# A change to a kernel

A Trainium2 kernel in raw Bass. Each change is traced through the code before it is run; then its result is given, and at the end why.

## The inputs

From the reference program:

~~~python
kernel_name = 'mk_hybrid_d1_jaxref_r8_07c625'
~~~

The reference program's inputs, by name, type and shape:

~~~text
L0_attn_a_x: float32 [16, 256, 128]
L0_attn_a_wq: float32 [128, 128]
L0_attn_a_wk: float32 [128, 128]
L0_attn_a_wv: float32 [128, 128]
L0_attn_b_w_q: float32 [16, 64, 128]
L0_attn_b_w_k: float32 [16, 64, 128]
L0_attn_b_w_v: float32 [16, 64, 128]
L0_attn_b_w_o: float32 [1024, 128]
L0_ffn_W1: float32 [8, 128, 512]
L0_ffn_b1: float32 [8, 512]
L0_ffn_W2: float32 [8, 512, 128]
L0_ffn_b2: float32 [8, 128]
L0_ffn_Wr: float32 [128, 8]
L0_ffn_br: float32 [8]
~~~

## The kernel

This version passes the check below. Parts that the changes do not touch are left out, as marked.

~~~python
from contextlib import ExitStack
import numpy as np
import concourse.bass as bass
from concourse import mybir
F32 = mybir.dt.float32
F32R = mybir.dt.float32r
BF16 = mybir.dt.bfloat16
I32 = mybir.dt.int32
ALU = mybir.AluOpType
ACT = mybir.ActivationFunctionType
AX = mybir.AxisListType
P = 128
NB, M, D = 16, 256, 128
TPB = M // P
NT = NB * TPB
H, DK = 16, 64
NPAIR = H // 2
E, F = 8, 512
FC = F // P
GROUPS = 2
GB = NB // GROUPS
GT = GB * TPB
NJ = GT + E - 1
NL = GROUPS * NJ
DI = D + 1
NONE = GT * P
W1W = F + FC
W2W = FC * D + D
RING = 4
EPS = 1e-5
SCALE_B = float(1.0 / np.sqrt(np.float32(DK)))
MASKED, HIGHEST = -3.0e38, 3.4e38
LENT = 20
XCHUNKS = ((0, 4), (4, NJ))
C_ID, C_UP, C_ONE = 0, P, 2 * P
C_ZERO, C_MASK = 3 * P, 4 * P
C_E8 = 5 * P
C_SCAN = C_E8 + E
C_TILE = C_SCAN + E * GT
C_W = C_TILE + NJ * E
def one_pass(ap):
    return ap.bitcast(F32R)
def ds(i, n=1):
    return bass.ds(i, n)
def fixed(v):
    return isinstance(v, int)
def wait(eng, sem, value):
    if not fixed(value) or value > 0:
        eng.wait_ge(sem, value)
def peeled(body, first, last, n=2):
    for s in range(first, last):
        body(s, s % n)
QUADS = NPAIR // 2
S_BANKS, T_BANK, QK_BANK, OUT_BANK, V_BANK = (0, 1, 2, 3), 4, 5, 6, 7
ONCE_BANK = S_BANKS[1]
def by_halves(ap):
    return ap.rearrange("p (t w h c) -> p t w h c", t=TPB, w=2, h=2)
def expert_steps(eng, step, first=0, beside=None):
    second, tail = NJ // RING * RING, NL // RING * RING
    peeled(step, first, 2 * RING, RING)
    peeled(step, 2 * RING, second, RING)
    peeled(step, second, second + RING, RING)
    peeled(step, second + RING, tail, RING)
    for s in range(tail, NL + 5):
        step(s, s % RING)
        if beside is not None and NL <= s < NL + 4:
            beside(s - NL)
def has(b, n=NB):
    return not fixed(b) or 0 <= b < n
def build(nc, ids, x, wqkv_a, rope, w_q, w_k, wv_b, w_o, W1, b1t, W2, b2, Wr, br, cst, out):
    ctx = ExitStack()
    with ctx:
        def sb(name, shape, dt=F32):
            return ctx.enter_context(nc.sbuf_tensor(name, shape, dt))
        def sem(name):
            return ctx.enter_context(nc.semaphore(name))
        xs_dram = [nc.dram_tensor(f"xs_dram{k}", [P * NJ, DI], F32, kind="Internal").ap() for k in range(4)]
        yt_dram = [nc.dram_tensor(f"yt_dram{k}", [NONE + P * NJ, D], F32, kind="Internal").ap() for k in range(4)]
        X = sb("X", [P, NT, D])
        idle = sb("idle", [P, 512], BF16)
        CST = sb("CST", [P, C_W])
# ... lines 82 to 85 left out
        WQKV = sb("WQKV", [P, 3 * D])
        ROPE = sb("ROPE", [P, 3, TPB, D // 2])
        WQKh, WQKl = (sb(n, [P, 2, H * DK]) for n in ("WQKh", "WQKl"))
        WVBh, WVBl = (sb(n, [P, H * DK]) for n in ("WVBh", "WVBl"))
        WO = sb("WO", [P, NPAIR, D])
        W1S = sb("W1S", [P, E, W1W])
        W2S = sb("W2S", [P, E, W2W])
        WRS = sb("WRS", [P, E])
        BRS = sb("BRS", [P, E])
        LN = {}
        for n in "AFB":
            LN[n] = {
                "stats": sb(f"stats{n}", [P, 2, TPB, 6]), "mv": sb(f"mv{n}", [P, 2, TPB, 2]),
                "var": sb(f"var{n}", [P, 2, TPB]), "rstd": sb(f"rstd{n}", [P, 2, TPB]),
                "out": LN["A"]["out"] if n == "B" else None if n == "F" else sb(f"ln{n}", [P, 2, TPB, D]),
                "s_stats": sem(f"ln{n}_stats"), "s_mv": sem(f"ln{n}_mv"), "s_var": sem(f"ln{n}_var"),
                "s_rstd": sem(f"ln{n}_rstd"), "s_out": sem(f"ln{n}_out"),
            }
        TOK = sb("TOK", [P, NT, DI])
        XY = sb("XY", [P, NL, DI])
# ... lines 106 to 113 left out
        va = sb("va", [P, 2, TPB, D + 1])
        nbF = sb("nbF", [P, 2, TPB])
        nba, ria = (sb(n, [P, 2, TPB]) for n in ("nba", "ria"))
        pa = lent[:, 0:2 * TPB * M].rearrange("p (a b m) -> p a b m", a=2, b=TPB)
        pTa = lent[:, 2 * TPB * M:4 * TPB * M].rearrange("p (a b m) -> p a b m", a=2, b=TPB)
# ... lines 119 to 124 left out
        WQKB = yT[:, 0].rearrange("p a m -> p (a m)").rearrange("p (a c) -> p a c", a=2)
        WVB = pb.rearrange("p a b -> p (a b)")[:, 0:H * DK]
# ... lines 127 to 130 left out
        LG = sb("LG", [P, NT, E])
        GATE = sb("GATE", [P, NT])
        IDS = sb("IDS", [P, NT + NJ], I32)
        POS = sb("POS", [P, NT], I32)
        TE = sb("TE", [P, NL], I32)
# ... lines 136 to 157 left out
        PS = ctx.enter_context(nc.psum_tensor("PS", [P, 8, 512], F32))
# ... lines 159 to 161 left out
        s_castb, s_zero, s_idle = sem("consts_cast"), sem("zeros_set"), sem("idle_set")
        (a_xT_ps, a_xT, a_qkv_ps, a_qks, a_sin, a_rot, a_rope, a_qkT_ps, a_qkT, a_v, a_scores, a_nb, a_exp, a_rinv, a_pT_ps, a_pT,
         a_out_ps, a_x) = (sem("a_" + n) for n in (
             "xT_ps", "xT", "qkv_ps", "qks", "sin", "rot", "rope", "qkT_ps", "qkT", "v", "scores", "nb", "exp", "rinv", "pT_ps",
             "pT", "out_ps", "x"))
        r_xT_ps, r_xT, r_lg_ps, r_lg = (sem("r_" + n) for n in ("xT_ps", "xT", "lg_ps", "lg"))
        s_nbF = sem("lnF_shift")
        r_step, r_exp, r_pre_ps = (sem("r_" + n) for n in ("step", "exp", "pre_ps"))
        scattered = [sem(f"scattered{k}") for k in range(4)]
        gathered = [sem(f"gathered{k}") for k in range(4)]
# ... lines 172 to 233 left out
        def _(pool):
# ... lines 235 to 238 left out
            pool.wait_ge(s_castb, 1)
            def rstd(ln, n, slot):
                pool.wait_ge(ln["s_var"], n + 1)
                nc.gpsimd.tensor_tensor(ln["rstd"][:, slot, :], ln["var"][:, slot, :], half[:, :],
                                        ALU.pow).then_inc(ln["s_rstd"], 1)
            def scatter(k, t):
                tile = GT * (k % GROUPS) + t
                nc.gpsimd.indirect_dma_start(
                    out=xs_dram[k], out_offset=bass.IndirectOffsetOnAxis(ap=POS[:, tile:tile + 1], axis=0),
                    in_=TOK[:, tile, :], in_offset=None).then_inc(scattered[k], 16)
            def before_scatters(k):
                pool.wait_ge(r_step, STEPS * (k + 1))
                pool.wait_ge(LN["F"]["s_out"], GB * (k + 1))
                pool.wait_ge(s_xs0, 64)
            def give_back(k):
                for j in range(NJ):
                    if k == 1 and j == LENT:
                        attn_b(0, 0)
                    tile = NJ * (k % GROUPS) + j
                    pool.wait_ge(f_y, NJ * k + j + 1)
                    nc.gpsimd.indirect_dma_start(
                        out=yt_dram[k],
                        out_offset=bass.IndirectOffsetOnAxis(ap=XY[:, tile, D:DI].bitcast(I32), axis=0),
                        in_=XY[:, tile, 0:D], in_offset=None).then_inc(
                            lent_returned if k == 1 and j < LENT else returned[k], 16)
            def attn_a(s, u):
                if has(s - 4):
                    rstd(LN["F"], s - 4, u)
                if has(s):
                    rstd(LN["A"], s, u)
                b = s - 1
                if has(b):
                    pool.wait_ge(a_qks, b + 1)
                    wait(pool, a_rope, b)
                    if fixed(b) and b == 0:
                        pool.wait_ge(s_wa, 32)
                    for h in range(2):
                        last = nc.gpsimd.tensor_tensor(by_halves(rot[:, 1, :])[:, :, :, h, :],
                                                       by_halves(qks)[:, :, :, 1 - h, :],
                                                       ROPE[:, 1 + h, :, None, :].to_broadcast([P, TPB, 2, D // 2]), ALU.mult)
                    last.then_inc(a_sin, 1)
            peeled(attn_a, 0, 8)
            peeled(attn_a, 8, ROUTE0_AT - 1)
            attn_a(ROUTE0_AT - 1, 0)
            for s in range(ROUTE0_AT, NB + 5):
                attn_a(s, s % 2)
                if s == ROUTE0_AT + 2:
                    before_scatters(0)
                t0 = sum(SCATTERS_A[:s - ROUTE0_AT])
                for t in range(t0, t0 + SCATTERS_A[s - ROUTE0_AT]):
                    scatter(0, t)
            before_scatters(1)
# ... lines 291 to 293 left out
            def attn_b(s, u, more=None):
                hb, fb, gb, v = s - 1, s - 2, s - 3, (u + 1) % 2
                for q in range(QUADS):
                    b, t = (hb, q - 1) if q >= 1 else (fb, QUADS - 1)
                    for i in range(4):
                        if has(b):
                            pool.wait_ge(b_rinv, b * H + (4 * t + i + 1))
                            pool.sem_inc(pool_waited)
                            nc.gpsimd.tensor_scalar(pb[:, i, 0:P], pb[:, i, 0:P], rib[:, i, 0:1], 1.0,
                                                    ALU.mult, ALU.mult)
                            nc.gpsimd.tensor_scalar(pb[:, i, P:3 * P], pb[:, i, P:3 * P],
                                                    rib[:, i, 1:2], 1.0, ALU.mult, ALU.mult).then_inc(b_p, 1)
                        if more is not None:
                            more(4 * q + i)
                    if q == 1 and has(s):
                        rstd(LN["B"], s, u)
                    if q == 3 and has(fb):
                        rstd(LN["F"], fb + NB, u)
            def scatter2(h):
                if h == 0:
                    before_scatters(2)
                scatter(2, h)
# ... lines 316 to 330 left out
        def _(act):
            def router_copy(n, slot, bank):
                act.wait_ge(r_xT_ps, n + 1)
                wait(act, r_lg_ps, n - 1)
                nc.scalar.copy(fT[:, slot, :], PS[:, bank, 0:M]).then_inc(r_xT, 1)
            def attn_a(s, u, beside=None):
                v = (u + 1) % 2
                b = s - 1
                if has(b):
                    act.wait_ge(a_xT_ps, b + 1)
                    wait(act, a_qkv_ps, b - 1)
                    nc.scalar.copy(xnT[:, v, :], PS[:, 4, 0:M]).then_inc(a_xT, 1)
# ... lines 343 to 351 left out
                if has(b):
                    act.wait_ge(a_qkT_ps, b + 1)
                    wait(act, a_scores, b)
                    nc.scalar.copy(qkT.rearrange("p w m -> p (w m)"), PS[:, 5, :]).then_inc(a_qkT, 1)
                b = s - 1
                if has(b):
# ... lines 358 to 360 left out
                    nc.scalar.copy(qks.rearrange("p (t c) -> p t c", t=TPB), PS[:, 0:TPB, 0:2 * D]).then_inc(a_qks, 1)
                if beside is not None:
                    beside()
                b = s - 4
                if has(b):
                    act.wait_ge(s_nbF, b + 1)
                    for i in range(TPB):
                        last = nc.scalar.activation(TOK[:, TPB * b + i, 0:D], X[:, ds(TPB * b + i), :], ACT.Identity,
                                                    bias=nbF[:, u, i:i + 1], scale=LN["F"]["rstd"][:, u, i:i + 1])
                    last.then_inc(LN["F"]["s_out"], 1)
                b = s - 2
                if has(b):
                    act.wait_ge(a_nb, b + 1)
                    wait(act, a_pT_ps, b - 1)
                    for i in range(TPB):
                        last = nc.scalar.activation(pa[:, u, i, :], PS[:, 2, i * M:(i + 1) * M], ACT.Exp,
                                                    bias=nba[:, u, i:i + 1])
                    last.then_inc(a_exp, 1)
                b = s - 1
                if has(b):
                    wait(act, a_out_ps, b - 1)
                    nc.scalar.copy(va[:, v, :, 0:D], PS[:, 0:TPB, 2 * D:3 * D]).then_inc(a_v, 1)
            def route(k):
                act.wait_ge(r_step, STEPS * k + SHIFT_STEP)
                nc.scalar.activation(r_ex[:, :, :], r_sh[:, :, :], ACT.Exp).then_inc(r_exp, 1)
            def experts(layer):
                n0 = NL * layer
                def ring(j):
                    return n0 if fixed(j) and j < 2 else n0 + (j - 1)
                def step(s, u):
                    w, v = u % 2, (u + 1) % 2
# ... lines 392 to 406 left out
            def first_quarter(i):
                attn_b(0, 0, i, i + 1)
            def weight_parts(q):
                if q == 0:
                    act.wait_ge(s_wb, 64)
                c = slice(q % 2 * 512, q % 2 * 512 + 512)
                nc.scalar.copy(one_pass(WQKh[:, q // 2, c]), WQKB[:, q // 2, c]).then_inc(b_wh, 1)
            def attn_b(s, u, q0=0, q1=QUADS):
                hb, fb, gb, v = s - 1, s - 2, s - 3, (u + 1) % 2
                def exp(b, hh):
                    cnt = b * H + hh
                    act.wait_ge(b_nb, cnt + 1)
                    wait(act, b_pT_ps, cnt - 3)
                    wait(act, b_rinv, cnt - 3)
                    r, bank = hh % 4, S_BANKS[hh % 4]
                    nc.scalar.activation(pb[:, r, 0:P], PS[:, bank, 0:P], ACT.Exp, bias=nbb[:, r, 0:1],
                                         scale=-1.0, accum_out=rsb[:, r, 0:1])
                    nc.scalar.activation(pb[:, r, P:3 * P], PS[:, bank, P:3 * P], ACT.Exp,
                                         bias=nbb[:, r, 1:2], scale=-1.0,
                                         accum_out=rsb[:, r, 1:2]).then_inc(b_exp, 1)
                def qk_copy(n, i):
                    act.wait_ge(b_qk_ps, n + 1)
                    wait(act, b_s_ps, n - 1)
                    nc.scalar.copy(qk[:, i, :, :].rearrange("p a m -> p (a m)"), PS[:, QK_BANK, :]).then_inc(b_qk, 1)
                def y_copy(b, pair, bank):
                    act.wait_ge(b_av, b * NPAIR + (pair + 1))
                    if pair == 0:
                        wait(act, b_out_ps, b - 1)
                    nc.scalar.copy(yT[:, v if b is hb else u, pair, :], PS[:, bank, 0:M]).then_inc(b_y, 1)
# ... lines 436 to 463 left out
            peeled(attn_a, 0, 8)
            peeled(attn_a, 8, ROUTE0_AT - 1)
            for s in range(ROUTE0_AT - 1, NB + 5):
                attn_a(s, s % 2, (lambda: route(0)) if s == ROUTE0_AT else None)
                if s >= NB + 1:
                    weight_parts(s - (NB + 1))
# ... lines 470 to 474 left out
            attn_b(ROUTE2_AT, 1, 0, 1)
            route(2)
            attn_b(ROUTE2_AT, 1, 1, QUADS)
            peeled(attn_b, 12, 16)
            peeled(attn_b, 16, 19)
            experts(1)
        @block.vector
        def _(dve):
            nc.vector.memset(va[:, :, :, D:D + 1], 1.0)
            nc.vector.memset(idle[:, :], 0.0).then_inc(s_idle, 1)
            dve.wait_ge(s_cst, 16)
            nc.vector.tensor_copy(upperb[:, :], CST[:, C_UP:C_UP + P])
            nc.vector.tensor_copy(onesb[:, :], CST[:, C_ONE:C_ONE + P])
            nc.vector.memset(half[:, :], -0.5).then_inc(s_castb, 1)
            def bn_stats(ln, n, tile, slot):
                dve.sem_inc(dve_waited)
                for i in range(TPB):
                    last = nc.vector.bn_stats(ln["stats"][:, slot, i, :], X[:, ds(tile + i), :])
                last.then_inc(ln["s_stats"], 1)
            def bn_aggr(ln, n, slot):
                dve.wait_ge(ln["s_stats"], n + 1)
                dve.sem_inc(dve_waited)
                for i in range(TPB):
                    last = nc.vector.bn_aggr(ln["mv"][:, slot, i, :], ln["stats"][:, slot, i, :])
                last.then_inc(ln["s_mv"], 1)
            def norm_var(ln, n, slot):
                dve.wait_ge(ln["s_mv"], n + 1)
                nc.vector.tensor_scalar(ln["var"][:, slot, :], ln["mv"][:, slot, :, 1], EPS, None,
                                        ALU.add).then_inc(ln["s_var"], 1)
            def norm_stats(ln, n, tile, slot):
                bn_stats(ln, n, tile, slot)
                bn_aggr(ln, n, slot)
                norm_var(ln, n, slot)
            def norm_apply(ln, n, tile, slot):
                dve.wait_ge(ln["s_rstd"], n + 1)
                for i in range(TPB):
                    to = TOK[:, tile + i, 0:D] if ln is LN["F"] else ln["out"][:, slot, i, :]
                    last = nc.vector.tensor_scalar(to, X[:, ds(tile + i), :],
                                                   ln["mv"][:, slot, i, 0:1], ln["rstd"][:, slot, i:i + 1],
                                                   ALU.subtract, ALU.mult)
                last.then_inc(ln["s_out"], 1)
            def logits(n, tile, bank):
                dve.wait_ge(r_lg_ps, n + 1)
                nc.vector.tensor_tensor(LG[:, ds(tile, TPB), :],
                                        PS[:, bank, M:M + TPB * E].rearrange("p (t e) -> p t e", t=TPB),
                                        BRS[:, None, :].to_broadcast([P, TPB, E]), ALU.add).then_inc(r_lg, 1)
            def attn_a(s, u, parts=()):
                v = (u + 1) % 2
                def part():
                    for _ in parts:
                        return
                if fixed(s) and s == 0:
                    dve.wait_ge(s_x0, 16)
                if fixed(s) and s == 2:
                    dve.wait_ge(s_x1, 16)
                f = s - 4
                if has(f):
                    dve.wait_ge(a_out_ps, f + 1)
                    out_ps = PS[:, 6, 0:TPB * DI].rearrange("p (t d) -> p t d", t=TPB)
                    nc.vector.reciprocal(ria[:, u, :], out_ps[:, :, D]).then_inc(a_rinv, 1)
                if has(s):
                    bn_stats(LN["A"], s, TPB * s, u)
                if has(f):
                    dve.wait_ge(a_rinv, f + 1)
                    for i in range(TPB):
                        last = nc.vector.scalar_tensor_tensor(
                            out=X[:, ds(TPB * f + i), :], in0=out_ps[:, i, 0:D], scalar=ria[:, u, i:i + 1],
                            in1=X[:, ds(TPB * f + i), :], op0=ALU.mult, op1=ALU.add)
                    last.then_inc(a_x, 1)
                    dve.wait_ge(a_x, f + 1)
                    bn_stats(LN["F"], f, TPB * f, u)
                part()
                if has(f):
                    bn_aggr(LN["F"], f, u)
                part()
                if has(s):
                    bn_aggr(LN["A"], s, u)
                part()
                if has(f):
                    wait(dve, LN["F"]["s_out"], f - 1)
                    norm_var(LN["F"], f, u)
                part()
                if has(s):
                    norm_var(LN["A"], s, u)
                part()
                if fixed(s) and s == 1:
                    norm_apply(LN["A"], s, TPB * s, u)
                b = s - 1
                if has(b):
                    dve.wait_ge(a_qks, b + 1)
                    if fixed(b) and b == 0:
                        dve.wait_ge(s_wa, 32)
                    wait(dve, a_rope, b)
                    nc.vector.tensor_tensor(rot[:, 0, :].rearrange("p (t g c) -> p t g c", t=TPB, g=4),
                                            qks.rearrange("p (t g c) -> p t g c", t=TPB, g=4),
                                            ROPE[:, 0, :, None, :].to_broadcast([P, TPB, 4, D // 2]),
                                            ALU.mult).then_inc(a_rot, 1)
                part()
                if has(f):
                    dve.wait_ge(LN["F"]["s_rstd"], f + 1)
                    nc.vector.scalar_tensor_tensor(out=nbF[:, u, :], in0=LN["F"]["mv"][:, u, :, 0], scalar=-1.0,
                                                   in1=LN["F"]["rstd"][:, u, :], op0=ALU.mult,
                                                   op1=ALU.mult).then_inc(s_nbF, 1)
                part()
                b = s - 2
                if has(b):
                    dve.wait_ge(a_scores, b + 1)
                    wait(dve, a_exp, b - 1)
                    nc.vector.reduce_max(nba[:, u, :], PS[:, 2, :].rearrange("p (t m) -> p t m", t=TPB),
                                         AX.X, negate=True).then_inc(a_nb, 1)
                part()
                b = s - 5
                if has(b):
                    if fixed(b) and b == 0:
                        dve.wait_ge(s_wr, 32)
                    logits(b, TPB * b, 7)
                part()
                if has(s) and not (fixed(s) and s == 1):
                    if not fixed(s) or s >= 2:
                        dve.wait_ge(a_xT_ps, s - 1)
                    norm_apply(LN["A"], s, TPB * s, u)
                part()
                b = s - 1
                if has(b):
                    dve.wait_ge(a_rot, b + 1)
                    dve.wait_ge(a_sin, b + 1)
                    wait(dve, a_qkT_ps, b)
                    nc.vector.tensor_tensor(qkn, rot[:, 0, :], rot[:, 1, :], ALU.add).then_inc(a_rope, 1)
                part()
            def route(k):
                g = k % GROUPS
                t0 = g * GT
                lg = LG[:, t0:t0 + GT, :]
                done = [STEPS * k]
                def then(ins):
                    done[0] += 1
                    ins.then_inc(r_step, 1)
                    yield
                    dve.wait_ge(r_step, done[0])
                def over_e(ap):
                    return ap.unsqueeze(2).to_broadcast([P, GT, E])
                dve.wait_ge(r_lg, GB * (k + 1))
                yield from then(nc.vector.reduce_max(r_mx[:, :], lg, AX.X))
                yield from then(nc.vector.tensor_tensor(r_sh[:, :, :], lg, over_e(r_mx[:, :]), ALU.subtract))
                yield from then(nc.vector.tensor_tensor(r_eq[:, :, :], lg, over_e(r_mx[:, :]), ALU.is_equal))
                e8 = CST[:, C_E8:C_E8 + E]
                yield from then(nc.vector.tensor_tensor(r_eq[:, :, :], r_eq[:, :, :], e8[:, None, :].to_broadcast([P, GT, E]),
                                             ALU.mult))
                yield from then(nc.vector.reduce_max(r_best[:, :], r_eq[:, :, :], AX.X))
                yield from then(nc.vector.tensor_tensor(r_hot[:, :, :].rearrange("p e t -> p t e"),
                                             e8[:, None, :].to_broadcast([P, GT, E]), over_e(r_best[:, :]),
                                             ALU.is_equal))
                dve.wait_ge(r_exp, k + 1)
                yield from then(nc.vector.reduce_sum(r_den[:, :], r_ex[:, :, :], AX.X))
                yield from then(nc.vector.reciprocal(GATE[:, t0:t0 + GT], r_den[:, :]))
                dve.wait_ge(r_pre_ps, k + 1)
                yield from then(nc.vector.tensor_copy(r_ps[:, :], PS[:, ROUTE_PLACES[k][0], ROUTE_PLACES[k][1]:ROUTE_PLACES[k][1] + 2 * E * GT]))
                assert done[0] == STEPS * k + READ_STEP
                pre = r_ps[:, 0:E * GT].rearrange("p (e t) -> p e t", e=E)
                tot = r_ps[:, E * GT:2 * E * GT]
                yield from then(nc.vector.tensor_tensor_scan(r_inc[:, :, :].rearrange("p e t -> p (e t)"),
                                                  CST[:, C_SCAN:C_SCAN + E * GT], tot, 0.0, ALU.mult, ALU.add))
                yield from then(nc.vector.tensor_tensor(r_exc[:, :, :].rearrange("p e t -> p (e t)"),
                                             r_inc[:, :, :].rearrange("p e t -> p (e t)"), tot, ALU.subtract))
                yield from then(nc.vector.tensor_scalar(r_cnt[:, :], r_inc[:, :, GT - 1], float(P - 1), None, ALU.add))
                yield from then(nc.vector.tensor_scalar(r_cnts[:, :], r_cnt[:, :], 7, None, ALU.logical_shift_right))
                yield from then(nc.vector.tensor_copy(r_nt[:, :], r_cnts[:, :]))
                yield from then(nc.vector.tensor_tensor_scan(r_cum[:, :], CST[:, C_ONE:C_ONE + E], r_nt[:, :], 0.0,
                                                  ALU.mult, ALU.add))
                yield from then(nc.vector.tensor_tensor(r_base[:, :], r_cum[:, :], r_nt[:, :], ALU.subtract))
                yield from then(nc.vector.scalar_tensor_tensor(
                    out=r_exc[:, :, :], in0=r_base[:, :].unsqueeze(2).to_broadcast([P, E, GT]), scalar=float(P),
                    in1=r_exc[:, :, :], op0=ALU.mult, op1=ALU.add))
                yield from then(nc.vector.tensor_tensor(r_exc[:, :, :], pre, r_exc[:, :, :], ALU.add))
                yield from then(nc.vector.tensor_tensor(r_exc[:, :, :], r_exc[:, :, :], r_hot[:, :, :], ALU.mult))
                yield from then(nc.vector.reduce_sum(r_pos[:, :], r_exc[:, :, :].rearrange("p e t -> p t e"), AX.X))
                yield from then(nc.vector.tensor_copy(r_posi[:, :], r_pos[:, :]))
                yield from then(nc.vector.tensor_scalar(r_tile[:, :], r_posi[:, :], 7, None, ALU.logical_shift_right))
                yield from then(nc.vector.tensor_copy(r_tilef[:, :], r_tile[:, :]))
                yield from then(nc.vector.tensor_scalar(r_pos[:, :], r_pos[:, :], float(NJ), None, ALU.mult))
                yield from then(nc.vector.scalar_tensor_tensor(out=POS[:, t0:t0 + GT], in0=r_tilef[:, :],
                                                    scalar=float(1 - NJ * P), in1=r_pos[:, :], op0=ALU.mult,
                                                    op1=ALU.add))
                yield from then(nc.vector.tensor_tensor(
                    r_cmp[:, :, :], CST[:, C_TILE:C_TILE + NJ * E].rearrange("p (j e) -> p j e", e=E),
                    r_cum[:, None, :].to_broadcast([P, NJ, E]), ALU.is_ge))
                yield from then(nc.vector.reduce_sum(r_te[:, :], r_cmp[:, :, :], AX.X))
                yield from then(nc.vector.tensor_scalar(TE[:, g * NJ:(g + 1) * NJ], r_te[:, :], float(E - 1), None, ALU.min))
                assert done[0] == STEPS * (k + 1), done[0]
            def experts(layer):
                n0 = NL * layer
                def ring(j):
                    return n0 if fixed(j) and j < 2 else n0 + (j - 1)
                def step(s, u):
                    v, w, r = (u + 1) % 2, u % 2, u % RING
                    if has(s - 2, NL):
                        e = dve.value_load(TE[0:1, ds(s - 2)], min_val=0, max_val=E - 1)
                    j = s - 5
                    if has(j, NL):
                        n = n0 + j
                        dve.wait_ge(f_y_ps, n + 1)
                        nc.vector.tensor_tensor(XY[:, ds(j), 0:D], PS[:, 6 + v, 0:D],
                                                w2b2[:, (u - 5) % RING, FC * D:W2W], ALU.add).then_inc(f_y, 1)
                    j = s - 2
                    if has(j, NL):
                        n = n0 + j
                        if fixed(j) and j == 0 and layer == 0:
                            dve.wait_ge(s_w1, 32)
                            dve.wait_ge(s_w2, 16 * (FC + 1))
                        wait(dve, f_h_ps, ring(j))
                        wait(dve, f_gelu, ring(j))
                        nc.vector.tensor_copy(w1b1[:, w, :], W1S[:, ds(e), :])
                        wait(dve, f_y, n0 if fixed(j) and j < RING else n0 + (j - (RING - 1)))
                        nc.vector.tensor_copy(w2b2[:, (u - 2) % RING, :], W2S[:, ds(e), :]).then_inc(f_w, 1)
                    j = s
                    if has(j, NL):
                        for kk in range(GROUPS):
                            for c, (j0, _) in enumerate(XCHUNKS):
                                if fixed(j) and j == (kk * NJ if kk else j0):
                                    dve.wait_ge(xs_in[GROUPS * layer + kk][c], 16)
                        wait(dve, f_xT_ps, ring(j))
# ... lines 696 to 702 left out
            def first_quarter(i):
                attn_b(0, 0, i, i + 1)
            def weight_parts(q):
                c = slice(q % 2 * 512, q % 2 * 512 + 512)
                dve.wait_ge(b_wh, q + 1)
                nc.vector.tensor_tensor(one_pass(WQKl[:, q // 2, c]), WQKB[:, q // 2, c], WQKh[:, q // 2, c],
                                        ALU.subtract).then_inc(b_wl, 1)
            def combine(tile, s_inc):
                for i in range(TPB):
                    last = nc.vector.scalar_tensor_tensor(
                        out=X[:, ds(tile + i), :], in0=TOK[:, ds(tile + i), 0:D], scalar=GATE[:, ds(tile + i)],
                        in1=X[:, ds(tile + i), :], op0=ALU.mult, op1=ALU.add)
                if s_inc is not None:
                    last.then_inc(s_inc, 1)
            def attn_b(s, u, q0=0, q1=QUADS, parts=(), so_many=(0, 0, 0, 0)):
                hb, fb, gb, v = s - 1, s - 2, s - 3, (u + 1) % 2
                def maximum(b, hh):
                    dve.wait_ge(b_s_ps, b * NPAIR + (hh // 2 + 1))
                    dve.sem_inc(dve_waited)
                    for c0, c1, m in ((0, P, C_MASK), (P, 3 * P, C_ZERO)):
                        ps = PS[:, S_BANKS[hh % 4], c0:c1]
                        last = nc.vector.tensor_tensor_reduce(
                            ps, ps, CST[:, m:m + c1 - c0], -SCALE_B, HIGHEST, ALU.add, ALU.min,
                            nbb[:, hh % 4, c0 // P:c0 // P + 1])
                    last.then_inc(b_nb, 1)
                def reciprocal(b, hh):
                    cnt = b * H + hh
                    dve.wait_ge(b_exp, cnt + 1)
                    wait(dve, b_p, cnt - 3)
                    nc.vector.reciprocal(rib[:, hh % 4, :], rsb[:, hh % 4, :]).then_inc(b_rinv, 1)
                def pT_copy(b, hh, bank):
                    dve.wait_ge(b_pT_ps, b * H + (hh + 1))
                    wait(dve, b_av, b * NPAIR + (hh // 2 - 1))
                    nc.vector.tensor_copy(pT[:, hh % 4, :], PS[:, bank, 0:3 * P]).then_inc(b_pT, 1)
                def part(left):
                    left[0] -= 1
                    if left[0] >= 0:
                        for _ in parts:
                            return
                for q in range(q0, q1):
# ... lines 743 to 750 left out
                    if q != 2:
                        part(left)
                    if has(b):
                        reciprocal(b, 4 * t)
                    if has(bb):
                        pT_copy(bb, 2 * pair + 1, V_BANK)
                    if q != 2:
                        part(left)
                    if has(b):
                        maximum(b, 4 * t + 2)
                        reciprocal(b, 4 * t + 1)
                    if q != 2:
                        part(left)
                    if has(b):
                        maximum(b, 4 * t + 3)
                    if q != 2:
                        part(left)
                    if q == 2 and has(fb):
                        dve.wait_ge(b_out_ps, fb + 1)
                        if fixed(s) and s == ROUTE2_AT:
                            dve.wait_ge(r_pre_ps, 3)
                        nc.vector.tensor_tensor(X[:, ds(TPB * fb, TPB), :],
                                                PS[:, OUT_BANK, 0:TPB * D].rearrange("p (t d) -> p t d", t=TPB),
                                                X[:, ds(TPB * fb, TPB), :], ALU.add).then_inc(b_x, 1)
                    if has(b):
                        reciprocal(b, 4 * t + 2)
                    part(left)
                    if has(b):
                        pT_copy(b, 4 * t, S_BANKS[0])
                    part(left)
                    if has(b):
                        pT_copy(b, 4 * t + 1, T_BANK)
                    part(left)
                    if q == 2 and has(gb):
                        logits(gb + NB, TPB * gb, ONCE_BANK)
                    if q == 3 and has(s):
                        dve.wait_ge(b_xT, s + 1)
                        nc.vector.tensor_tensor(one_pass(xl[:, u, :]), PS[:, ONCE_BANK, 0:M], xh[:, u, :],
                                                ALU.subtract).then_inc(b_xl, 1)
                    if q == 0 and has(s):
                        if fixed(s) and s in (0, GB):
                            dve.wait_ge(gathered[s // GB], 16)
                        combine(TPB * s, b_comb)
                    if q == 0 and has(gb):
                        norm_apply(LN["F"], gb + NB, TPB * gb, v)
                    if q == 1 and has(s):
                        dve.wait_ge(b_comb, s + 1)
                        bn_stats(LN["B"], s, TPB * s, u)
                        bn_aggr(LN["B"], s, u)
                        norm_var(LN["B"], s, u)
                    if q == 2 and has(s):
                        wait(dve, b_xT_ps, s - 1)
                        norm_apply(LN["B"], s, TPB * s, u)
                    if q == 3 and has(fb):
                        dve.wait_ge(b_x, fb + 1)
                        bn_stats(LN["F"], fb + NB, TPB * fb, u)
                        bn_aggr(LN["F"], fb + NB, u)
                        norm_var(LN["F"], fb + NB, u)
                    part(left)
                    if has(b):
                        reciprocal(b, 4 * t + 3)
                    while left[0] > 0:
                        part(left)
            peeled(attn_a, 0, 8)
            peeled(attn_a, 8, ROUTE0_AT - 1)
            parts = route(0)
            for s in range(ROUTE0_AT - 1, NB + 5):
                attn_a(s, s % 2, parts if s >= ROUTE0_AT else ())
                if s == ROUTE0_AT + 2:
                    for _ in parts:
                        pass
                if s >= NB + 1:
                    weight_parts(s - (NB + 1))
            experts(0)
            dve.wait_ge(b_wh, 5)
            nc.vector.tensor_tensor(one_pass(WVBl[:, :]), WVB, WVBh[:, :], ALU.subtract).then_inc(b_wl, 1)
            peeled(attn_b, 1, 4)
            peeled(attn_b, 4, 8)
            peeled(attn_b, 8, ROUTE2_AT)
            parts = route(2)
            attn_b(ROUTE2_AT, 1, parts=parts, so_many=(6, 2, 4, 7))
            attn_b(ROUTE2_AT + 1, 0, parts=parts, so_many=(7, 3, 0, 0))
            attn_b(ROUTE2_AT + 2, 1)
            peeled(attn_b, 14, 16)
            peeled(attn_b, 16, 19)
            experts(1)
            dve.wait_ge(gathered[2], 16)
            for q in range(8):
                if q >= 4:
                    dve.wait_ge(last_gathered[q - 4], 16)
                for b in range(2):
                    combine(4 * q + TPB * b, x_done if b == 1 else None)
        @block.tensor
        def _(pe):
            mm, tr = nc.tensor.matmul, nc.tensor.transpose
            def split(ps, lhs, rhs):
                mm(ps, one_pass(lhs[0]), one_pass(rhs[0]), start=True, stop=False)
                mm(ps, one_pass(lhs[0]), one_pass(rhs[1]), start=False, stop=False)
                return mm(ps, one_pass(lhs[1]), one_pass(rhs[0]), start=False, stop=True)
            def keep_clock(n, bank):
                for _ in range(n):
                    mm(PS[:, bank, :], idle[:, 0:P], idle[:, :], start=True, stop=True)
            def router_T(n, bank):
                pe.wait_ge(LN["F"]["s_out"], n + 1)
                for i in range(TPB):
                    last = tr(PS[:, bank, i * P:(i + 1) * P], TOK[:, TPB * (n % NB) + i, 0:D], ident)
                last.then_inc(r_xT_ps, 1)
            def router(n, slot, bank):
                pe.wait_ge(r_xT, n + 1)
                for i in range(TPB):
                    last = mm(PS[:, bank, M + i * E:M + (i + 1) * E], fT[:, slot, i * P:(i + 1) * P], WRS[:, :],
                              start=True, stop=True)
                last.then_inc(r_lg_ps, 1)
            def attn_a(s, u, beside=None):
                v = (u + 1) % 2
                b = s - 1
                if has(b):
                    pe.wait_ge(LN["A"]["s_out"], b + 1)
                    wait(pe, a_xT, b)
                    for i in range(TPB):
                        last = tr(PS[:, 4, i * P:(i + 1) * P], LN["A"]["out"][:, v, i, :], ident)
                    last.then_inc(a_xT_ps, 1)
                b = s - 5
                if has(b):
                    if fixed(b) and b == 0:
                        pe.wait_ge(s_wr, 32)
                    wait(pe, r_lg, b)
                    router_T(b, 7)
                b = s - 3
                if has(b):
                    pe.wait_ge(a_exp, b + 1)
                    wait(pe, a_pT, b)
                    for kc in range(TPB):
                        for i in range(TPB):
                            last = tr(PS[:, 3, kc * M + i * P:kc * M + (i + 1) * P],
                                      pa[:, v, i, kc * P:(kc + 1) * P], ident)
                    last.then_inc(a_pT_ps, 1)
                b = s - 2
                if has(b):
                    pe.wait_ge(a_rope, b + 1)
                    wait(pe, a_qkT, b)
                    for i in range(TPB):
                        for w in range(2):
                            last = tr(PS[:, 5, w * M + i * P:w * M + (i + 1) * P], qkn[:, (2 * i + w) * D:(2 * i + w + 1) * D],
                                      ident)
                    last.then_inc(a_qkT_ps, 1)
                b = s - 1
                if has(b):
                    if fixed(b) and b == 0:
                        pe.wait_ge(s_wa, 32)
                    pe.wait_ge(a_xT, b + 1)
                    wait(pe, a_v, b)
                    for i in range(TPB):
                        last = mm(PS[:, i, 0:3 * D], xnT[:, v, i * P:(i + 1) * P], WQKV[:, :], start=True, stop=True)
                    last.then_inc(a_qkv_ps, 1)
                b = s - 2
                if has(b):
                    pe.wait_ge(a_qkT, b + 1)
                    wait(pe, a_exp, b)
                    for i in range(TPB):
                        last = mm(PS[:, 2, i * M:(i + 1) * M], qkT[:, 0, i * P:(i + 1) * P], qkT[:, 1, :],
                                  start=True, stop=True)
                    last.then_inc(a_scores, 1)
                b = s - 5
                if has(b):
                    router(b, v, 7)
                if beside is not None:
                    beside()
                b = s - 3
                if has(b):
                    pe.wait_ge(a_pT, b + 1)
                    pe.wait_ge(a_v, b + 1)
                    wait(pe, a_x, b)
                    for i in range(TPB):
                        for kc in range(TPB):
                            last = mm(PS[:, 6, i * DI:(i + 1) * DI], pTa[:, v, kc, i * P:(i + 1) * P],
                                      va[:, v, kc, :], start=kc == 0, stop=kc == TPB - 1)
                    last.then_inc(a_out_ps, 1)
            def route(k):
                bank, c0 = ROUTE_PLACES[k]
                pe.wait_ge(r_step, STEPS * k + HOT_STEP)
                hot = r_hot[:, :, :].rearrange("p e t -> p (e t)")
                mm(PS[:, bank, c0:c0 + E * GT], upperb[:, :], hot, start=True, stop=True)
                mm(PS[:, bank, c0 + E * GT:c0 + 2 * E * GT], onesb[:, :], hot, start=True,
                   stop=True).then_inc(r_pre_ps, 1)
            def experts(layer):
                n0 = NL * layer
                def ring(j):
                    return n0 if fixed(j) and j < 2 else n0 + (j - 1)
                def step(s, u):
                    v, w, r = (u + 1) % 2, u % 2, u % RING
                    j = s - 1
                    if has(j, NL):
                        n = n0 + j
                        pe.wait_ge(f_in, n + 1)
                        wait(pe, f_xT, ring(j))
                        tr(PS[:, 2 + v, 0:P], xs1[:, v, :], ident).then_inc(f_xT_ps, 1)
                    j = s - 3
                    if has(j, NL):
                        n = n0 + j
                        pe.wait_ge(f_xT, n + 1)
                        pe.wait_ge(f_w, n + 1)
                        wait(pe, f_gelu, ring(j))
                        for c in range(FC):
                            last = mm(PS[:, v, c * P:(c + 1) * P], w1b1[:, v, c * P:(c + 1) * P], xsT[:, v, :],
                                      start=True, stop=True)
                        last.then_inc(f_h_ps, 1)
                    j = s - 4
# ... lines 959 to 973 left out
            def first_quarter(i):
                attn_b(0, 0, i, i + 1)
            def attn_b(s, u, q0=0, q1=QUADS):
                hb, fb, gb, v = s - 1, s - 2, s - 3, (u + 1) % 2
                def qk_project(p, x_):
                    for w in range(2):
                        last = split(PS[:, QK_BANK, w * M:(w + 1) * M],
                                     [w_[:, w, p * P:(p + 1) * P] for w_ in (WQKh, WQKl)], x_)
                    last.then_inc(b_qk_ps, 1)
                def transposes(b, hh, bank):
                    pe.wait_ge(b_p, b * H + (hh + 1))
                    for c in range(3):
                        last = tr(PS[:, bank, c * P:(c + 1) * P], pb[:, hh % 4, c * P:(c + 1) * P], ident)
                    last.then_inc(b_pT_ps, 1)
                def product(b, pair, bank):
                    for c, (k0, a0, a1) in enumerate(((0, 0, M), (P, M, 3 * P))):
                        for i in range(2):
                            hh = 2 * pair + i
                            last = mm(PS[i * DK:(i + 1) * DK, bank, k0:M],
                                      vb[:, v if b is hb else u, c, hh * DK:(hh + 1) * DK],
                                      pT[:, hh % 4, a0:a1], start=c == 0, stop=c == 1, skip_group_check=True)
                    last.then_inc(b_av, 1)
                def scores(n, half):
                    pe.wait_ge(b_qk, n + half + 1)
                    wait(pe, b_exp, 2 * (n + half) - 2)
                    for q0, k1, c0 in ((0, P, 0), (P, M, P)):
                        for i in range(2):
                            r = slice(i * DK, (i + 1) * DK)
                            last = mm(PS[:, S_BANKS[2 * half + i], c0:c0 + k1], qk[r, half, 0, q0:q0 + P],
                                      qk[r, half, 1, 0:k1], start=True, stop=True)
                    last.then_inc(b_s_ps, 1)
                for q in range(q0, q1):
# ... lines 1006 to 1021 left out
                    if has(ob):
                        if q == 3:
                            wait(pe, b_x, ob)
                            if fixed(s) and s == ROUTE2_AT:
                                pe.wait_ge(r_step, STEPS * 2 + READ_STEP)
                        pe.wait_ge(b_y, ob * NPAIR + (k0 + 2))
                        for k in (k0, k0 + 1):
                            for i in range(TPB):
                                last = mm(PS[:, OUT_BANK, i * D:(i + 1) * D], yT[:, slot, k, i * P:(i + 1) * P],
                                          WO[:, k, :], start=k == 0 and i == 0, stop=k == NPAIR - 1,
                                          skip_group_check=True)
                        if q == 2:
                            last.then_inc(b_out_ps, 1)
                    if fixed(s) and s == ROUTE2_AT and q == 2:
                        route(2)
                    if has(bb):
# ... lines 1038 to 1053 left out
                    if q == 2 and has(gb):
                        router(gb + NB, v, ONCE_BANK)
                        if fixed(s) and s >= NB + 1:
                            keep_clock((11, 10)[s - (NB + 1)], T_BANK)
                    if q == 3 and has(s):
# ... lines 1059 to 1086 left out
            peeled(attn_a, 0, 8)
            peeled(attn_a, 8, ROUTE0_AT - 1)
            for s in range(ROUTE0_AT - 1, NB + 5):
                attn_a(s, s % 2, (lambda: route(0)) if s == ROUTE0_AT else None)
                if s >= NB + 2:
                    keep_clock((7, 10, 10)[s - (NB + 2)], 4)
# ... lines 1093 to 1102 left out
STEPS, SHIFT_STEP, HOT_STEP, READ_STEP = 28, 2, 6, 9
ROUTE2_AT = 11
ROUTE0_AT = 13
SCATTERS_A = (0, 0, 2, 2, 3, 3, 3, 3)
ROUTE_PLACES = ((4, M), (5, 0), (6, M), (5, 0))
STEP_BEHIND = ((22, 26, 28), (4, 8, 12, 16, 20, 24, 28))
SCATTER_PACE = (tuple(2 + t for t in range(GT)), tuple(7 + 3 * t // 4 for t in range(GT)))
_OUT = (NB, M, D)
# ... lines 1111 to 1128 left out
def kernel(**inputs):
# ... lines 1130 to 1155 left out
    args = [nc.dram_tensor(n, v.shape, mybir.dt.from_np(v.dtype), kind="ExternalInput").ap()
            for n, v in arrays.items()]
    out = nc.dram_tensor("out_dram", _OUT, F32, kind="ExternalOutput").ap()
# ... lines 1159 to 1162 left out
~~~

## The check

Each version is built for the chip and then run in the instruction-level simulator with its race detector on. The run must end, and the outputs must be finite and agree with the reference within bounds. A version can fail by a data race, a semaphore race, a deadlock, NaN or inf, wrong values, a read of memory that it has not written, or a refusal by the build. The simulator fills memory that was never written with NaN and refuses most reads of bytes that still belong to an earlier tile.

## Change 1, to the kernel above

~~~diff
--- before.py
+++ after.py
@@ -557,8 +557,24 @@
                 if has(s):
                     norm_var(LN["A"], s, u)
                 part()
-                if fixed(s) and s == 1:
+                part()
+                if has(f):
+                    dve.wait_ge(LN["F"]["s_rstd"], f + 1)
+                    nc.vector.scalar_tensor_tensor(out=nbF[:, u, :], in0=LN["F"]["mv"][:, u, :, 0], scalar=-1.0,
+                                                   in1=LN["F"]["rstd"][:, u, :], op0=ALU.mult,
+                                                   op1=ALU.mult).then_inc(s_nbF, 1)
+                if has(s):
+                    if not fixed(s) or s >= 2:
+                        dve.wait_ge(a_xT_ps, s - 1)
                     norm_apply(LN["A"], s, TPB * s, u)
+                part()
+                b = s - 2
+                if has(b):
+                    dve.wait_ge(a_scores, b + 1)
+                    wait(dve, a_exp, b - 1)
+                    nc.vector.reduce_max(nba[:, u, :], PS[:, 2, :].rearrange("p (t m) -> p t m", t=TPB),
+                                         AX.X, negate=True).then_inc(a_nb, 1)
+                part()
                 b = s - 1
                 if has(b):
                     dve.wait_ge(a_qks, b + 1)
@@ -569,30 +585,12 @@
                                             qks.rearrange("p (t g c) -> p t g c", t=TPB, g=4),
                                             ROPE[:, 0, :, None, :].to_broadcast([P, TPB, 4, D // 2]),
                                             ALU.mult).then_inc(a_rot, 1)
-                part()
-                if has(f):
-                    dve.wait_ge(LN["F"]["s_rstd"], f + 1)
-                    nc.vector.scalar_tensor_tensor(out=nbF[:, u, :], in0=LN["F"]["mv"][:, u, :, 0], scalar=-1.0,
-                                                   in1=LN["F"]["rstd"][:, u, :], op0=ALU.mult,
-                                                   op1=ALU.mult).then_inc(s_nbF, 1)
-                part()
-                b = s - 2
-                if has(b):
-                    dve.wait_ge(a_scores, b + 1)
-                    wait(dve, a_exp, b - 1)
-                    nc.vector.reduce_max(nba[:, u, :], PS[:, 2, :].rearrange("p (t m) -> p t m", t=TPB),
-                                         AX.X, negate=True).then_inc(a_nb, 1)
-                part()
                 b = s - 5
                 if has(b):
                     if fixed(b) and b == 0:
                         dve.wait_ge(s_wr, 32)
                     logits(b, TPB * b, 7)
                 part()
-                if has(s) and not (fixed(s) and s == 1):
-                    if not fixed(s) or s >= 2:
-                        dve.wait_ge(a_xT_ps, s - 1)
-                    norm_apply(LN["A"], s, TPB * s, u)
                 part()
                 b = s - 1
                 if has(b):
~~~

### Trace

1. The diff, hunk by hunk, all inside the vector engine's `attn_a`:
   - Hunk 1 drops the `s == 1` guard and adds a bare `part()`. It then places `nbF` (writes `nbF[:, u]`, inc `s_nbF`), `norm_apply(LN["A"], s, ...)` with its `a_xT_ps` wait, `part()`, `reduce_max` (PSUM bank 2, `nba`, inc `a_nb`) and `part()` ahead of the `rot` multiply.
   - Hunk 2 removes the old copies of `nbF`, `reduce_max` and `norm_apply`. `logits` now follows `rot` directly, then two `part()` calls, then `qkn`.

2. Count of parts. Before: five up to `norm_var(LN["A"])`, then after `rot`, `nbF`, `reduce_max`, `logits`, `norm_apply` and `qkn`: 11. After: five, one bare, one after `norm_apply`, one after `reduce_max`, two after `logits`, one after `qkn`: 11. The 28 route steps still span s=13, 14, 15.

3. First trips. s=0 and s=1: `norm_apply` runs without an `a_xT_ps` wait, as earlier; output slots 0 and 1 are fresh. At s=2 it waits `a_xT_ps >= 1`, the transposes of block 0 from slot 0. The overwrite of `ln["out"]` therefore keeps its own wait.

4. Could the reorder deadlock? Middle trip s=10: `norm_apply` needs `s_rstd >= 11`; pool runs `rstd` F 6, then A 10, both fed by `norm_var` calls already issued. `reduce_max` needs `a_scores >= 9`, for block 8. In tensor stage 10 that follows `a_rope >= 9` (vector stage 9), `a_xT >= 10` and `a_qkT >= 9`. None needs the `rot` of stage 10. No cycle appears in the printed lines. Last trips: at s=20, f=16 and s are both out of range, so only guarded blocks vanish.

5. `nbF[:, u]` reuse: `wait(dve, LN["F"]["s_out"], f - 1)` before `norm_var` covers the scalar engine's read from block f-2, and still precedes the moved write. `nba` keeps `wait(dve, a_exp, b - 1)`, and bank 2 keeps its `a_scores` wait, which stands behind the tensor engine's `wait(pe, a_exp, b)`. For `qks`, some of the scalar engine's waits are left out; however, `a_qkv_ps` for block s-1 follows the tensor engine's `a_rope >= s-1`, which implies the previous `rot` and the pool's product finished. These hold.

6. Which later instructions relied on `norm_apply` being late? Its increment `s_out` releases `pe.wait_ge(LN["A"]["s_out"], b + 1)` and then `tr(PS[:, 4, i * P:(i + 1) * P], ...)`, a write to bank 4. Does anything else touch bank 4? `ROUTE_PLACES[0]` is `(4, M)`: route 0 writes columns 256 to 511 of bank 4, and vector step 9 reads them with `tensor_copy(r_ps, PS[:, 4, 256:512])`.

7. At s=13, step 9 is the ninth part. Before the change its order was `logits(8)`, part 9 (the bank 4 read), then `norm_apply(13)`. The tensor engine's stage 14 transposes wait `s_out >= 14`, so they came after that read, the vector queue being strict FIFO and its operations draining in turn. After the change `norm_apply(13)` stands between parts 6 and 7, ahead of steps 7, 8 and 9. `s_out` can reach 14 before the read is issued.

8. Does another wait hold the transposes? After `route(0)` in stage 13 the tensor engine runs the output product of block 10, with `a_pT >= 11`, `a_v >= 11` and `a_x >= 10`. `a_x >= 10` is met before stage 13's parts. Stage 14 then adds only `a_xT >= 13`, met by the scalar copy of block 12. The first later vector wait is `a_rope >= 13` in the qkT transposes, after the bank 4 writes. Route 2, by contrast, has an explicit `r_step ... READ_STEP` wait before writing its shared bank.

9. So the vector read of bank 4, columns 256-511, and the tensor write of columns 0-255 on all partitions are unordered. The Trainium skill's page on PSUM states that two engines on one bank and quadrant collide even at disjoint columns, and that ordering must be by bank, not address. The scalar copy of block 13 out of bank 4 follows those transposes, and is likewise unordered with the read.

10. Weighing: waits for operands and slots survive and no cycle was found. The lost order between step 9's read and the stage 14 transposes is the one fault. In time the read probably falls during the four output matmuls, so a detector looking only at actual overlap could miss it; one working from ordering should report it. The forecast is a bank conflict on PSUM bank 4.

Verdict before the run: it fails with a data race (chance of passing: 17 in 100).

### Result

The version failed with a data race.

~~~text
PsumBankConflict: PSUM bank conflict (core 0): DVE READ(PS) and the earlier PE WRITE(PS) both use PSUM bank 4, partitions 0-31, and nothing orders them: the earlier instruction is PE instruction #272 and engine DVE is only synchronized with PE instructions through #266.
Prior Instruction I-12607 :  PE Matmult out=[dt.float32@PS_set+2176:[[4096, 128], [1, 128]]] in=[dt.float32@CST_set:[[960, 128], [1, 128]], dt.float32@lnA_set+384:[[512, 128], [1, 128]]] start_tensor_calc=True stop_tensor_calc=True is_transpose=True tile_size=(128, 128) tile_position=(0, 0)  update:S[a_xT_ps]++1
Current Instruction I-5829 : DVE TensorCopy wait:S[r_pre_ps]>=1 out=[dt.float32@r_ps_set:[[256, 128], [1, 256]]] in=[dt.float32@PS_set+2304:[[4096, 128], [1, 256]]]  update:S[r_step]++1
~~~

## Trying a fix

Step 7 found the early release and step 9 the collision. PE's #272 at `PS_set+2176`, reading `lnA_set+384`, is block 13's second transpose; DVE's copy from `PS_set+2304` is route step 9. #266 is likely `route(0)`'s last matmul. Stage 14 needs the missing `READ_STEP` wait.

~~~diff
--- before.py
+++ after.py
@@ -866,4 +866,6 @@
                     pe.wait_ge(LN["A"]["s_out"], b + 1)
                     wait(pe, a_xT, b)
+                    if fixed(s) and s == ROUTE0_AT + 1:
+                        pe.wait_ge(r_step, READ_STEP)
                     for i in range(TPB):
                         last = tr(PS[:, 4, i * P:(i + 1) * P], LN["A"]["out"][:, v, i, :], ident)
~~~

`r_step` reaches 9 only when the bank 4 copy completes, so the stage 14 transposes and the scalar copy behind them follow it. Later increments come after the counted ones, so the count is safe. The copy needs only stage 13 work of the tensor engine, including `route(0)`, so no cycle appears. The left-out lines could still hide a second fault among the moved instructions, but the other bank and slot waits are intact. Chance of passing: 91 in 100.

The patched version passed the check.

The run confirms that one wait at stage 14 closes the bank 4 conflict without a deadlock; the patched version was not run on a chip. The patch cures the fault. It gives up the early release only where the stage 14 transposes would pass route step 9. Holding `norm_apply` for s=13 until after part 9 would also order them, but would take back the move in that stage. The reading of #266 fits the count: the four output matmuls of block 10 and the two transposes of block 13 make up #267 to #272.

## Why change 1 failed

The Trainium skill's PSUM page gives the rule: two engines must be ordered by bank and quadrant, and disjoint columns of one bank still collide.

Before the change the stage 14 transposes were protected only indirectly: the `norm_apply` whose increment released them stood behind the bank 4 copy on the vector queue. A chip could give wrong results too: that page reports `PSUM_COLLISION` and wrong read data when such accesses overlap. Whether they overlap on a chip was not run.

The trace in hindsight. Steps 6, 7 and 9 decided it and hold, and step 7 names the lost order. One statement in step 8 is false: "The first later vector wait is `a_rope >= 13`". Stage 14 has b=9 for the router, and `wait(pe, r_lg, b)` there waits for `r_lg >= 9`, raised by the vector engine's `logits(8)`. It stands before the qkT transposes, but still after the bank 4 writes, so the finding holds.

Step 10's "the read probably falls during the four output matmuls" was a guess. The message speaks against it: it calls the PE transpose the earlier access, and that transpose stands behind those four matmuls on its queue.

Step 5 on `qks` rested partly on left-out scalar waits. Step 9's second hazard, the scalar copy of block 13, is gone in the patched version: it waits on `a_xT_ps`, whose transposes now follow the read.

To carry over. When an instruction whose increment releases another engine is moved earlier, list the accesses it used to follow on its own queue. Check, by bank and quadrant in PSUM and by bytes in SBUF, whether the released engine's accesses conflict with one of them and no other wait orders the two.
